# A change to a kernel

A Trainium2 kernel in raw Bass. Each change is traced through the code before it is run; then its result is given, and at the end why.

## The inputs

From the reference program:

~~~python
kernel_name = 'mk_lm_tower_d1_tok_ids1024_r4_c5c45f'
~~~

The reference program's inputs, by name, type and shape:

~~~text
x: int32 [64, 128]
L0_tok_token_table: float32 [12500, 128]
L0_tok_op_table: float32 [10, 128]
L0_tok_var_table: float32 [10, 128]
L0_tok_const_table: float32 [10, 128]
L0_tok_struct_table: float32 [10, 128]
L0_tok_special_table: float32 [12460, 128]
L0_attn_W_qkv: float32 [256, 768]
L0_attn_b_qkv: float32 [768]
L0_attn_W_proj: float32 [256, 256]
L0_attn_b_proj: float32 [256]
L0_ffn_sim_matrix: float32 [256, 16]
L0_ffn_gates: float32 [16]
L0_ffn_q_proj: float32 [16, 256, 128]
L0_ffn_k_proj: float32 [16, 256, 128]
L0_ffn_v_proj: float32 [16, 256, 128]
L0_ffn_o_proj: float32 [16, 128, 256]
~~~

## The kernel

This version passes the check below. Parts that the changes do not touch are left out, as marked.

~~~python
from contextlib import ExitStack
import concourse.bass as bass
from concourse import mybir
F32 = mybir.dt.float32
F32R = mybir.dt.float32r
I32 = mybir.dt.int32
U32 = mybir.dt.uint32
ALU = mybir.AluOpType
ACT = mybir.ActivationFunctionType
AX_X = mybir.AxisListType.X
P = 128
LN_EPS = 1e-5
NORM_EPS = 1e-12
DEN_EPS = 1e-6
MASKED = -1.0e30
P1_STEPS = ["ln1_stats", "ln1_moments", "ln2_stats", "ln2_moments", "roots_in", "roots", "centers", "x1_normed", "x1_turned", "x1_T", "x1_lo", "qk_product", "v_product", "qk_negative", "qk_exp", "v_copied",
            "phi", "phi_q_turned", "kv_product", "phi_q_T", "kv_masked", "attn_sums", "attn_den", "attn_z",
# ... lines 18 to 25 left out
class Tile:
    def __init__(self, c, j=None, turns=None):
        self.c, self.j = c, j
        self.p, self.q = c % 2, c % 4
        self.t = c if j is None else j * 4 + c
        self.half = c // 2 if j is None else j * 2 + c // 2
        self.quarter = c // 4 if j is None else j + c // 4
        self.turns, self.eighth = turns, None
        if turns is not None or j is None:
            self.eighth = c // 8 if j is None else turns + c // 8
    def shift(self, k):
        return Tile(self.c + k, self.j, self.turns)
    @property
    def exists(self):
        return self.j is not None or self.c >= 0
    def inside(self, n):
        return self.j is not None or 0 <= self.c < n
def run(eng, step, first, last, low, high, turn=4):
    for c in range(first, low):
        step(Tile(c))
    with eng.Fori(0, (high + 1 - low) // turn) as j:
        for k in range(turn):
            step(Tile(low + k, j) if turn == 4 else Tile(low + k, j * 2, j))
    for c in range(high + 1, last + 1):
        step(Tile(c))
def build(nc, x_turned, embed, W_qkv, b_qkv, W_proj, b_proj, sim_matrix, gates, q_proj, k_proj, v_proj, o_proj, out):
    T, B = x_turned.shape
    C = embed.shape[1]
# ... lines 54 to 58 left out
    HG = P // D
    G = C // P
    KVW = P + 2
    NUMW = P + HG
    HALF_SCALE = float(HD) ** -0.25
    REGION = (B + 1) * T
    PAIR_TILES = 2 * B + E
    WEIGHTS_FROM, DUMMIES_FROM = 7, 20
    QUAD = 4
    GROUPS = [(t, QUAD) for t in range(0, B - 8, QUAD)] + [(t, 2) for t in range(B - 8, B, 2)]
    N_ROOTS = B + 3
    N_X2, N_RAW = 10, 4
    LAST_STEP = B + 3
    TAIL_STEP = B - 3
    EARLY_TOKENS = B // 2
    EARLY = 2 * EARLY_TOKENS - E
    EARLY_Y = 6
    BIAS_LOW = 32
    OSLOT = E // 2
    POOL_SLOTS = (0, 3, 6)
    DVE_SLOTS = [s for s in range(OSLOT) if s not in POOL_SLOTS]
    N_POOLED = 2 * len(POOL_SLOTS) - 2
    assert T == P and HD == P and C == 2 * P and E == 16 and B == 4 * E and PAIR_TILES % 8 == 0
    assert EARLY <= 2 * EARLY_TOKENS - (E - 1) and EARLY % 24 == 0 and PAIR_TILES - EARLY <= P
    sorted_x = nc.dram_tensor("sorted_x", [E * REGION + E * P, C], F32, kind="Internal").ap()
    sorted_y = nc.dram_tensor("sorted_y", [PAIR_TILES * P, Y], F32, kind="Internal").ap()
    h2_rows = nc.dram_tensor("h2_rows", [B, T, C], F32, kind="Internal").ap()
    with ExitStack() as ctx:
        def sb(name, shape, dt=F32):
            return ctx.enter_context(nc.sbuf_tensor(name, shape, dt))
        def sem(name):
            return ctx.enter_context(nc.semaphore(name))
        def sems(name, n):
            return [sem(f"{name}{i}") for i in range(n)]
        ident = sb("ident", [P, P])
        x1T = sb("x1T", [P, C])
        causal, earlier = x1T[:, 0:P], x1T[:, P:2 * P]
        head_mask = sb("head_mask", [P, P])
        head_of_row = sb("head_of_row", [P, HG])
        ones = sb("ones", [P, P])
        ones_r = sb("ones_r", [P, P], F32R)
        earlier_r = sb("earlier_r", [P, P], F32R)
        ident_r = sb("ident_r", [P, P], F32R)
# ... lines 102 to 108 stand in the diff
        tile_row = sb("tile_row", [P, 1])
        waiter = sb("waiter", [P, 8])
        bias = sb("bias", [P, 3 * C], F32R)
        gate_bias = sb("gate_bias", [P, E])
        gate_tmp = sb("gate_tmp", [P, E])
        ids = sb("ids", [P, B], U32)
        w_attn = sb("w_attn", [P, CH, 3 * C])
        wq = [sb(f"wq_{n}", [P, E, CH, Y], F32R) for n in ("hi", "lo")]
        wo = [sb(f"wo_{n}", [P, E, C], F32R) for n in ("hi", "lo")]
        sim = sb("sim", [P, CH, E])
        sim_sq = sb("sim_sq", [P, CH, E])
        sim_norm = sb("sim_norm", [P, E])
        sim_inv = sb("sim_inv", [P, E])
        simn = sb("simn", [P, CH, E])
        h4 = sb("h4", [P, 4, C])
        h2 = [sb(f"h2_{p}", [P, C]) for p in range(2)]
        stats = sb("stats", [P, 4, 6])
        moments = sb("moments", [P, N_ROOTS, 2, 2])
        roots_in = sb("roots_in", [P, N_ROOTS, 3])
        roots = sb("roots", [P, N_ROOTS, 3])
        centers = sb("centers", [P, N_ROOTS, 2])
        x1 = sb("x1", [P, C])
        x2T = sb("x2T", [P, C])
        qk_neg = sb("qk_neg", [P, 2 * C])
        qk_e = sb("qk_e", [P, 2 * C])
        phi = sb("phi", [P, 2 * C])
        vx = sb("vx", [P, G, KVW])
        pqT = sb("pqT", [P, G, P])
        kvm = sb("kvm", [P, G, NUMW])
        den = sb("den", [P, G, HG])
        zden = sb("zden", [P, G, HG])
        attn = sb("attn", [P, C])
        scaled = sb("scaled", [P, QUAD, E])
        top = sb("top", [P, B, 8])
        top_at = sb("top_at", [P, B, 8], U32)
        energy = sb("energy", [P, QUAD])
        is_one = sb("is_one", [P, QUAD, E])
# ... lines 146 to 164 left out
        before = sb("before", [P, E])
# ... lines 166 to 219 left out
        ps_sums = ps_sumb[:, 0:G * NUMW].rearrange("p (g n) -> p g n", g=G)
        ps_logits = [ps_gate[:, n * QUAD * E:(n + 1) * QUAD * E].rearrange("p (t e) -> p t e", e=E) for n in range(2)]
        ps_rank = ps_sumb[:, G * NUMW:G * NUMW + QUAD * E].rearrange("p (t e) -> p t e", e=E)
        ps_count = ps_sumb[:, G * NUMW + QUAD * E:G * NUMW + QUAD * E + E]
        ps_early = ps_sumb[0:1, G * NUMW + QUAD * E + E:G * NUMW + QUAD * E + E + 2 * EARLY]
# ... lines 225 to 229 left out
        done = {s: sem(s) for s in P1_STEPS + GATE_STEPS + P2_STEPS + DENSE_STEPS + P3_STEPS}
# ... lines 231 to 238 left out
        routed = sem("routed")
        routed_v = sem("routed_v")
        bias_cleared = sem("bias_cleared")
        ids_loaded = sem("ids_loaded")
        inputs_loaded = sem("inputs_loaded")
        attn_loaded = sem("attn_loaded")
        dummies_zeroed = sem("dummies_zeroed")
        ident_ready = sem("ident_ready")
        moments_set = sem("moments_set")
        consts_base = sem("consts_base")
        consts_ready = sem("consts_ready")
        setup_v = sem("setup_v")
        setup_own = sem("setup_own")
        setup_p = sem("setup_p")
        setup_a = sem("setup_a")
        setup_t = sem("setup_t")
        table_v = sem("table_v")
        gate_own = sem("gate_own")
        table_t = sem("table_t")
        tables_ready = sem("tables_ready")
        fill_ready = sem("fill_ready")
        regions_filled = sem("regions_filled")
        pair_loaded = sems("pair_loaded", 8)
        y_stored = sems("y_stored", 4)
        y_stored_early = sems("y_stored_early", EARLY_Y // 2)
        early_v = sem("early_v")
        early_ready = sem("early_ready")
        y_ready = sem("y_ready")
        dense_loaded = sem("dense_loaded")
        dense_product = sem("dense_product")
        dense_added = sem("dense_added")
        dense_stored = sem("dense_stored")
        pairs_placed = sem("pairs_placed")
        y_filled = sem("y_filled")
        pairs_gathered = sems("pairs_gathered", 2)
        h2_loaded = sems("h2_loaded", 2)
        stored = sems("stored", 2)
        o_product = sem("o_product")
# ... lines 277 to 283 stand in the diff
            if g >= 0:
                eng.wait_ge(done[step], g + 1)
        def group_at(last):
            for g, (first, n) in enumerate(GROUPS):
                if first + n - 1 == last:
                    return g
            return None
        def group_of(t):
            return next(g for g, (first, n) in enumerate(GROUPS) if first <= t < first + n)
        def groups_ended(t):
            return sum(first + n - 1 <= t for first, n in GROUPS)
        def scatters_at(step):
            n_late = 2 * (B - 12)
            late = {B - 5: 2, B - 4: 3, B - 3: 3, B - 2: 4, B - 1: 4, B + 1: 4, B + 3: 4}
            if step <= B - 6:
                t = step - 7
                return [(t, n) for n in range(2)] if t >= 0 else []
            from_ = n_late + sum(k for at, k in late.items() if at < step)
            return [(m // 2, m % 2) for m in range(from_, from_ + late.get(step, 0))]
        def rows_before(g):
            return sum(n + 1 for _, n in GROUPS[:g])
        def over_quad(t, n):
            return t[:, :].unsqueeze(1).broadcast_to([P, n, E])
        def over_experts(t, n):
            return t.unsqueeze(2).broadcast_to([P, n, E])
        def weights_at(i):
            n = i - WEIGHTS_FROM
            return [n] if 0 <= n < 3 * E else []
        def o_weight_at(i):
            n = i.c - EARLY - 8
            return 3 * E + n if 0 <= n < E else None
        def scatter_done(eng, t):
            if t >= 0:
                eng.wait_ge(scattered[t % N_X2], 32 * (t // N_X2) + 32)
        def after(eng, step, tile):
            if tile.exists:
                eng.wait_ge(done[step] if isinstance(step, str) else step, tile.t + 1)
# ... lines 321 to 363 left out
        def run1(eng, step, last=TAIL_STEP - 1):
            for c in range(-7, last + 1):
                step(Tile(c))
        def run_early(eng, step, tail):
            for c in range(-2, EARLY):
                tail(c)
                step(Tile(c))
        def run2(eng, step):
            for c in range(EARLY, PAIR_TILES + 1):
                step(Tile(c))
        def run3(eng, step):
            for c in range(-4, B + 1):
                step(Tile(c))
# ... lines 377 to 411 left out
        def weight_lo(dve, n):
            dve.wait_ge(weights_hi, n + 1)
            dve.tensor_tensor(quarter_of((wq[1], wo[1]), n), like(n), quarter_of((wq[0], wo[0]), n).bitcast(F32),
                              ALU.subtract).then_inc(weights_lo, 1)
        block = ctx.enter_context(nc.Block())
        @block.sync
        def _(sp):
# ... lines 419 to 424 left out
            def step1(i):
                if 0 <= i.c - DUMMIES_FROM < E:
                    n = i.c - DUMMIES_FROM
                    if n == 0:
                        sp.wait_ge(consts_ready, N_CONSTS)
                    sp.dma_start(sorted_x[E * REGION + n * P:E * REGION + (n + 1) * P, :], zeros[:, :]
                                 ).then_inc(dummies_zeroed, 16)
                for n in weights_at(i.c):
# ... lines 433 to 459 left out
            after(sp, "h2", Tile(B - 5))
            for c in range(4):
                load_pair(Tile(c))
            step1(Tile(TAIL_STEP - 2))
            step1(Tile(TAIL_STEP - 1))
            after(sp, "kv_product", Tile(B - 1))
            after(sp, "qk_exp", Tile(B - 1))
            for c in range(4, 8):
                load_pair(Tile(c))
            step1(Tile(TAIL_STEP))
            for c in range(EARLY):
# ... lines 471 to 483 left out
                load_pair(Tile(c + 8))
                if c >= 2 and c % 2 == 0:
                    store_pair(Tile(c - 2))
            store_pair(Tile(EARLY - 2))
# ... lines 488 to 525 left out
            def step3(i):
                tile = i.shift(1)
                if tile.inside(B):
                    added_done(sp, tile.shift(-2), DVE_SLOTS[0], 0)
                    sp.dma_start(row_x[:, tile.p, :], h2_rows[tile.t]).then_inc(h2_loaded[tile.p], 16)
                tile = i.shift(-1)
                if tile.inside(B):
                    after(sp, "out_sum", tile)
                    sp.dma_start(out[tile.t], row_x[:, 2 + tile.p, :]).then_inc(stored[tile.p], 16)
            run3(sp, step3)
            for p in range(2):
                sp.wait_ge(stored[p], 16 * (B // 2))
        @block.gpsimd
        def _(pool):
            def offsets(index):
                return bass.IndirectOffsetOnAxis(ap=index, axis=0)
            def gather_rows(tile):
                if tile.inside(B):
                    pool.indirect_dma_start(out=h[tile.c % 8], out_offset=None, in_=embed,
                                            in_offset=offsets(ids[:, tile.c:tile.c + 1])
                                            ).then_inc(rows_gathered[tile.q], 16)
            pool.memset(bias_raw, 0.0).then_inc(bias_cleared, 1)
            pool.memset(ident[:, :], 0.0).then_inc(ident_ready, 1)
            pool.memset(moments[:, :, :, :], 1.0).then_inc(moments_set, 1)
            pool.wait_ge(ident_ready, 1)
            pool.affine_select(out=ident[:, :], in_=ident[:, :], compare_op=ALU.not_equal, fill=1.0, base=0,
                               pattern=[[-1, P]], channel_multiplier=1).then_inc(ident_ready, 1)
            pool.memset(causal, 0.0).then_inc(consts_base, 1)
            pool.memset(head_mask[:, :], 1.0).then_inc(consts_base, 1)
            pool.memset(head_of_row[:, :], 1.0).then_inc(consts_base, 1)
            pool.memset(earlier, 1.0).then_inc(consts_base, 1)
            pool.memset(ones[:, :], 1.0).then_inc(consts_ready, 1)
            pool.memset(minus_half[:, :], -0.5).then_inc(consts_ready, 1)
            pool.wait_ge(ids_loaded, 16)
            gather_rows(Tile(0))
            pool.memset(zeros[:, :], 0.0).then_inc(consts_ready, 1)
            pool.memset(vx[:, :, :], 1.0).then_inc(consts_ready, 1)
# ... lines 563 to 568 stand in the diff
            pool.iota(tile_no[:, :], pattern=[[P, 1]], base=0, channel_multiplier=1,
                      allow_small_or_imprecise_dtypes=True).then_inc(consts_ready, 1)
            pool.iota(tile_row[:, :], pattern=[[P * P, 1]], base=0, channel_multiplier=P,
                      allow_small_or_imprecise_dtypes=True).then_inc(consts_ready, 1)
            pool.iota(region_start[:, :], pattern=[[REGION, E]], base=0, channel_multiplier=0,
                      allow_small_or_imprecise_dtypes=True).then_inc(consts_ready, 1)
            pool.wait_ge(consts_base, 4)
            pool.affine_select(out=causal, in_=causal, compare_op=ALU.is_ge, fill=MASKED, base=0,
                               pattern=[[-1, P]], channel_multiplier=1).then_inc(consts_ready, 1)
            pool.affine_select(out=earlier, in_=earlier, compare_op=ALU.is_ge, fill=0.0, base=-1,
                               pattern=[[1, P]], channel_multiplier=-1).then_inc(consts_ready, 1)
            hm = head_mask[:, :].rearrange("p (h d) -> p h d", d=D)
            pool.affine_select(out=hm, in_=hm, compare_op=ALU.is_ge, fill=0.0, base=0,
                               pattern=[[-D, HG], [0, D]], channel_multiplier=1).then_inc(consts_base, 1)
            pool.affine_select(out=head_of_row[:, :], in_=head_of_row[:, :], compare_op=ALU.is_ge, fill=0.0,
                               base=0, pattern=[[-D, HG]], channel_multiplier=1).then_inc(consts_base, 1)
            pool.wait_ge(consts_base, 6)
            pool.affine_select(out=hm, in_=hm, compare_op=ALU.is_ge, fill=0.0, base=D - 1,
                               pattern=[[D, HG], [0, D]], channel_multiplier=-1).then_inc(consts_ready, 1)
            pool.affine_select(out=head_of_row[:, :], in_=head_of_row[:, :], compare_op=ALU.is_ge, fill=0.0,
                               base=D - 1, pattern=[[D, HG]], channel_multiplier=-1).then_inc(consts_ready, 1)
            pool.wait_ge(consts_ready, N_CONSTS)
            waits_taken = [0]
            def take_wait():
                n = waits_taken[0] % 8
                waits_taken[0] += 1
                pool.tensor_tensor(waiter[:, n:n + 1], ones[:, 0:1], ones[:, 0:1], ALU.add)
            first_gathers = {-5: (1,), -4: (2,), -3: (3, 4)}
            def step1(i):
                row = i.c + 4
                if 0 <= row < N_ROOTS:
                    pool.wait_ge(done["roots_in"], row + 1)
                    pool.tensor_tensor(roots[:, row, :], roots_in[:, row, :], minus_half[:, 0:3], ALU.pow
                                       ).then_inc(done["roots"], 1)
                if i.c == -1:
                    pool.wait_ge(setup_v, 4)
                    pool.tensor_tensor(sim_inv[:, :], sim_norm[:, :], minus_half[:, :], ALU.pow
                                       ).then_inc(setup_p, 1)
                for t in first_gathers.get(i.c, (i.c + 7,) if i.c >= -2 else ()):
                    gather_rows(Tile(t))
# ... lines 609 to 634 left out
            def dense_way():
                def token_tile(t, first):
                    pool.wait_ge(done["dense_moments"], t + 1)
                    pool.tensor_tensor(roots_in[:, 0, 0:1], moments[:, 0, 0, 1:2], eps[:, 0:1], ALU.add
# ... lines 639 to 666 left out
            def step3(i):
                tile = i.shift(4)
                if tile.inside(B):
                    pool.tensor_copy(pair_now[tile.q][:, :],
                                     pair_at[:, bass.ds(tile.t, 1), :].rearrange("p o n -> p (o n)")
                                     ).then_inc(done["pair_picked"], 1)
                    after(pool, "pair_picked", tile)
                    after(pool, "qkv_sum", tile.shift(-2))
                    take_wait()
                    for n in range(2):
                        pool.indirect_dma_start(out=row_y[:, 2 * tile.p + n, :], out_offset=None, in_=sorted_y,
                                                in_offset=offsets(pair_now[tile.q][:, n:n + 1])
                                                ).then_inc(pairs_gathered[tile.p], 16)
                if i.inside(B):
                    for s in POOL_SLOTS:
                        add_part(i, s)
            run3(pool, step3)
        @block.scalar
        def _(act):
            act.dma_start(w_attn[:, :, :], W_qkv.rearrange("(c p) n -> p c n", p=P)).then_inc(attn_loaded, 16)
            act.wait_ge(inputs_loaded, 64)
            act.activation(gate_bias[:, :], gate_tmp[:, :], ACT.Exp, scale=-1.0).then_inc(setup_a, 1)
            act.copy(bias[:, :], bias_raw).then_inc(setup_a, 1)
            act.wait_ge(attn_loaded, 16)
            act.copy(w_attn_s[0], w_attn[:, :, :]).then_inc(setup_a, 1)
            act.wait_ge(consts_ready, N_CONSTS)
            act.copy(earlier_r[:, :], earlier)
            act.copy(ident_r[:, :], ident[:, :])
            act.copy(causal_r[:, :], causal)
            act.copy(ones_r[:, :], ones[:, :]).then_inc(setup_a, 1)
            def second_norm(tile):
                t = tile.c
                scatter_done(act, t - N_X2)
                after(act, "centers", tile.shift(3))
                act.activation(x2[t % N_X2], h2[tile.p][:, :], ACT.Identity, scale=roots[:, t + 3, 1:2],
                               bias=centers[:, t + 3, 1:2]).then_inc(done["x2_normed"], 1)
            def second_turned(tile):
# ... lines 704 to 710 stand in the diff
                    act.activation(qk_neg[:, :], ps_qk[:, :], ACT.Relu, scale=-1.0
                                   ).then_inc(done["qk_negative"], 1)
                    after(act, "qk_negative", tile)
                    after(act, "phi", tile.shift(-1))
                    act.activation(qk_e[:, :], qk_neg[:, :], ACT.Exp, scale=-1.0).then_inc(done["qk_exp"], 1)
                tile = i.shift(4)
                if tile.inside(B):
                    t = tile.c
                    after(act, "x1_turned", tile.shift(-1))
                    after(act, "centers", tile)
                    act.activation(x1[:, :], h[t % 8], ACT.Identity, scale=roots[:, t, 0:1],
                                   bias=centers[:, t, 0:1]).then_inc(done["x1_normed"], 1)
                if i.shift(1).inside(B):
                    second_norm(i.shift(1))
                tile = i.shift(3)
                if tile.inside(B):
                    after(act, "v_product", tile)
                    after(act, "kv_product", tile.shift(-1))
                    act.copy(vx[:, :, 0:P], ps_v[:, 0:C].rearrange("p (g n) -> p g n", g=G)
                             ).then_inc(done["v_copied"], 1)
                tile = i.shift(4)
                if tile.inside(B):
                    after(act, "x1_turned", tile)
                    after(act, "v_product", tile.shift(-1))
                    act.copy(x1T_s[0], ps_x1[:, 0:C]).then_inc(done["x1_T"], 1)
                tile = i.shift(3)
                if tile.inside(B):
                    after(act, "phi_q_turned", tile)
                    after(act, "attn_sums", tile.shift(-1))
                    act.copy(pqT[:, :, :].rearrange("p g t -> p (g t)"), ps_pq[:, 0:C]
                             ).then_inc(done["phi_q_T"], 1)
                if i.shift(1).inside(B):
                    second_turned(i.shift(1))
                for n in weights_at(i.c):
                    weight_hi(act, n)
            run1(act, step1)
            def split_and_copy(i):
                tile = i.shift(2)
                if tile.inside(PAIR_TILES):
                    after(act, "pair_product", tile.shift(-4))
                    after(act, "pair_turned", tile)
                    act.copy(split[tile.q][0][:, :, :].rearrange("p c t -> p (c t)"),
                             ps_turn[tile.p][:, 0:C]).then_inc(done["pair_hi"], 1)
                if i.inside(PAIR_TILES) and i.p:
                    if i.c < EARLY_Y:
                        act.wait_ge(weights_lo, 3 * E)
                    y_landed(act, i)
                    after(act, "pair_copied", i.shift(-1))
                    after(act, "pair_product", i)
# ... lines 760 to 765 stand in the diff
                    second_turned(Tile(B - 2))
                    second_norm(Tile(B - 1))
                if k == 11:
                    second_turned(Tile(B - 1))
            run_early(act, split_and_copy, tail)
            def sorted_way():
                def step2(i):
                    split_and_copy(i)
                    if i.c == EARLY + 1:
                        act.wait_ge(weights_v, 3)
                        act.activation(gates_open[:, :], gap[:, :], ACT.Exp).then_inc(weights_a, 1)
                    if o_weight_at(i) is not None:
                        weight_hi(act, o_weight_at(i))
                run2(act, step2)
            def dense_way():
                act.wait_ge(weights_v, 2)
                act.activation(gates_shifted, gates_shifted, ACT.Exp).then_inc(weights_a, 1)
                for e in range(E):
                    weight_hi(act, 3 * E + e)
                def token_tile(t, first):
                    act.wait_ge(done["dense_turned"], t + 1)
                    act.copy(split[0][0][:, :, :].rearrange("p c t -> p (c t)"), ps_turn[0][:, 0:C]
                             ).then_inc(done["dense_hi"], 1)
                every_tile(act, token_tile)
            branch(act, sorted_way, dense_way)
            def scale_slot(tile, s):
                k = POOL_SLOTS.index(s)
                if k == 0:
                    after(act, "o_weights", tile)
                    added_done(act, tile.shift(-1), DVE_SLOTS[0], 1)
                pooled_done(act, tile.shift(-1), s)
                product_done(act, tile, s)
                part, ps = o_part[k], o_bank(tile, s)
                for j in range(2):
                    e = 2 * s + j
                    act.mul(part[:, j, :], ps[:, j * C:(j + 1) * C], rwo[tile.p][:, e:e + 1]).then_inc(o_scaled, 1)
            def step3(i):
                tile = i.shift(1)
                if tile.inside(B):
                    after(act, "scores_negmax", tile)
                    act.activation(pr[:, :], score, ACT.Exp, bias=sneg[:, 0:1], accum_out=psumm[:, 0:1]
# ... lines 807 to 837 left out
        def _(dve):
# ... lines 839 to 842 left out
            def bias_split():
                dve.wait_ge(setup_a, 2)
                last_row = slice(BIAS_LOW, BIAS_LOW + 1)
                dve.tensor_tensor(bias[last_row, :], bias_raw[last_row, :], bias[last_row, :].bitcast(F32),
# ... lines 847 to 919 left out
            def experts_chosen(g):
# ... lines 921 to 924 left out
                after(dve, "logits_product", Tile(first + n - 1))
# ... lines 926 to 958 left out
                if g:
                    dve.wait_ge(done["earlier_rows"], before - 1)
                    dve.tensor_copy(before_rows[:, 0, :], before_rows[:, GROUPS[g - 1][1], :].bitcast(F32)
                                    ).then_inc(done["earlier_rows"], 1)
                gate_wait(f"is_two {g}")
                dve.tensor_tensor(top_two[:, 0:n, :], is_one[:, 0:n, :], is_two[:, 0:n, :], ALU.add
                                  ).then_inc(gate_own, gate_count("top_two"))
                gate_wait("top_two")
                for t in range(n):
                    if before + t:
                        dve.wait_ge(done["earlier_rows"], before + t)
                    dve.tensor_tensor(before_rows[:, t + 1, :], before_rows[:, t, :].bitcast(F32),
                                      top_two[:, t, :].bitcast(F32), ALU.add).then_inc(done["earlier_rows"], 1)
            def rows_placed(g):
                first, n = GROUPS[g]
                tiles = slice(first, first + n)
                quad_done(dve, "rank_product", g)
                if g == EARLY_GROUP:
                    early_link(dve.tensor_copy(tiles_i[:, :], ps_count))
                if g == EARLY_GROUP + 3:
                    dve.tensor_copy(early_i[0:1, :, :].rearrange("p n t -> p (n t)"), ps_early
                                    ).then_inc(early_ready, 1)
                dve.tensor_tensor(ranks[:, 0:n, :], ps_rank[:, 0:n, :], over_quad(region_start, n), ALU.add
                                  ).then_inc(done["ranks"], 1)
                quad_done(dve, "ranks", g)
                dve.tensor_tensor(picked[:, 0, 0:n, :], ranks[:, 0:n, :], is_one[:, 0:n, :], ALU.mult
                                  ).then_inc(gate_own, gate_count("place_one"))
                dve.tensor_tensor(picked[:, 1, 0:n, :], ranks[:, 0:n, :], is_two[:, 0:n, :], ALU.mult
                                  ).then_inc(gate_own, gate_count("place_two"))
                gate_wait("place_one")
                dve.tensor_reduce(pair_in_x[:, tiles, 0], picked[:, 0, 0:n, :], AX_X, ALU.add)
                gate_wait("place_two")
                dve.tensor_reduce(pair_in_x[:, tiles, 1], picked[:, 1, 0:n, :], AX_X, ALU.add
                                  ).then_inc(gate_own, gate_count("position"))
                gate_wait("position")
                dve.tensor_copy(position_u[:, tiles, :], pair_in_x[:, tiles, :]).then_inc(done["position_index"], 1)
            def centers_formed(row):
# ... lines 996 to 1007 stand in the diff
                                  zden[:, :, :].unsqueeze(3).broadcast_to([P, G, HG, D]), ALU.mult
                                  ).then_inc(done["attn"], 1)
            def residual_added(tile):
                landed_half(dve, h2_stored, tile.shift(-2))
                after(dve, "x2_normed", tile.shift(-2))
                after(dve, "attn", tile)
                dve.tensor_tensor(h2[tile.p][:, :], h[tile.c % 8], attn[:, :], ALU.add).then_inc(done["h2"], 1)
# ... lines 1015 to 1020 stand in the diff
            def root_inputs(row, tile):
                after(dve, "ln1_moments", Tile(min(row, B - 1)))
                after(dve, "ln2_moments", tile)
                dve.tensor_scalar(roots_in[:, row, 0:2], moments[:, row, :, 1], LN_EPS, None, ALU.add)
                dve.tensor_scalar(roots_in[:, row, 2:3], moments[:, row, 1, 1:2], LN_EPS * NORM_EPS / C, None,
                                  ALU.add).then_inc(done["roots_in"], 1)
            def step1(i):
                x1_tile, attn_tile, phi_tile, ln1_tile, stats_tile = [i.shift(n) for n in (4, 2, 3, 5, 6)]
                row = i.c + 4
                if 0 <= row < N_ROOTS:
                    centers_formed(row)
                if i.c == -4:
                    bias_split()
                    dve.wait_ge(consts_ready, N_CONSTS)
                    row_stats(Tile(1), 0)
# ... lines 1036 to 1050 stand in the diff
                                      ).then_inc(done["x1_lo"], 1)
# ... lines 1052 to 1069 stand in the diff
                for back, piece in ((3, rows_placed), (2, rows_counted), (1, experts_numbered), (0, experts_chosen)):
                    g = group_at(i.c - back)
                    if g is not None:
                        piece(g)
                n = 2 * (i.c - EARLY_TOKENS - 3)
                for k in (n, n + 1):
                    if 0 <= k < N_EARLY_OPS:
                        early_table(k)
                if i.c == -5:
                    attn_weights_split()
                if stats_tile.inside(B) and i.c != -5:
                    row_stats(stats_tile, 1 - i.p)
            run1(dve, step1)
            chain = [0]
            def link(ins):
                chain[0] += 1
                ins.then_inc(table_v, 1)
                dve.wait_ge(table_v, chain[0])
            def final_table(n):
                if n == 0:
                    link(dve.tensor_tensor(next_row[:, :], ps_count, region_start[:, :], ALU.add))
                elif n == 1:
                    dve.tensor_copy(fill_i[:, :], next_row[0:1, :]).then_inc(fill_ready, 1)
                    link(dve.tensor_scalar(tiles_i[:, :], ps_count, float(P - 1), None, ALU.add))
                elif n == 2:
                    link(dve.tensor_reduce(third_max[:, :], top[:, :, 2], AX_X, ALU.max))
                elif n == 3:
                    link(dve.tensor_scalar(tiles_i[:, :], tiles_i[:, :], P.bit_length() - 1, None,
                                           ALU.arith_shift_right))
                elif n == 4:
                    link(dve.tensor_copy(tiles_f[:, :], tiles_i[:, :]))
                elif n == 5:
                    link(dve.tensor_tensor(tiles_f[:, :], tiles_f[:, :], used[:, 0:E], ALU.subtract))
                elif n == 6:
                    link(dve.tensor_tensor_scan(tiles_cum[:, :], ones[:, 0:E], tiles_f[:, :], 0.0, ALU.mult, ALU.add))
                elif n == 7:
                    link(dve.tensor_tensor(used_step[:, :], used_step[:, :], tiles_f[:, :], ALU.subtract))
                elif n == 8:
                    link(dve.tensor_tensor(full[:, 0, :], tiles_cum[:, :], tile_no[:, :].broadcast_to([P, E]),
                                           ALU.is_le))
                elif n == 9:
                    link(dve.tensor_tensor(full[:, 1, :], full[:, 0, :], used_step[:, :], ALU.mult))
                elif n == 10:
                    link(dve.tensor_reduce(n_full[:, :], full[:, :, :], AX_X, ALU.add))
                elif n == 11:
                    link(dve.scalar_tensor_tensor(tab_tmp[:, 0:1], n_full[:, 1:2], float(P), row_base[:, :],
                                                  ALU.mult, ALU.add))
                elif n == 12:
                    link(dve.tensor_scalar(tab[:, 0:1], n_full[:, 0:1], float(E - 1), None, ALU.min))
                elif n == 13:
                    link(dve.scalar_tensor_tensor(tab[:, 1:2], n_full[:, 0:1], float(REGION), tab_tmp[:, 0:1],
                                                  ALU.mult, ALU.add))
                elif n == 14:
                    link(dve.tensor_tensor(before[:, :], tiles_cum[:, :], tiles_f[:, :], ALU.subtract))
                elif n == 15:
                    link(dve.scalar_tensor_tensor(y_shift[:, :, 1], before[:, :], float(P), used_row[:, :],
                                                  ALU.mult, ALU.subtract))
                elif n == 16:
                    flat = y_shift[:, :, :].rearrange("p e n -> p (e n)")
                    link(dve.tensor_tensor(y_step[:, :], flat[:, 1:2 * E], flat[:, 0:2 * E - 1], ALU.subtract))
            N_FINAL_OPS = 17
            def split_and_copy(i):
                tile = i.shift(2)
                if tile.inside(PAIR_TILES):
                    after(dve, "pair_hi", tile)
                    hi, lo = [w[:, :, :].rearrange("p c t -> p (c t)") for w in split[tile.q]]
                    dve.tensor_tensor(lo, ps_turn[tile.p][:, 0:C], hi.bitcast(F32), ALU.subtract
                                      ).then_inc(done["pair_lo"], 1)
                if i.inside(PAIR_TILES) and not i.p:
                    y_landed(dve, i)
                    after(dve, "pair_copied", i.shift(-1))
                    after(dve, "pair_product", i)
                    pair, m = y_slot(i)
                    dve.tensor_copy(pair[:, m, :], ps_y[i.c % len(ps_y)][:, 0:Y]).then_inc(done["pair_copied"], 1)
# ... lines 1144 to 1152 stand in the diff
                    experts_chosen(last_group - 1)
                if k == 4:
                    centers_formed(N_ROOTS - 2)
                if k == 7:
                    centers_formed(N_ROOTS - 1)
                    rows_placed(last_group - 2)
                if k == 8:
                    experts_numbered(last_group - 1)
                if k == 9:
                    rows_counted(last_group - 1)
                if k == 13:
                    rows_placed(last_group - 1)
                if k == 15:
                    experts_chosen(last_group)
                if k == 16:
                    experts_numbered(last_group)
                if k == 17:
                    rows_counted(last_group)
                if k == 21:
                    rows_placed(last_group)
                if k >= 22:
                    for n in (2 * (k - 22), 2 * (k - 22) + 1):
                        if n < N_FINAL_OPS:
                            final_table(n)
                if k == 34:
                    dve.wait_ge(table_t, 2)
                    link(dve.tensor_reduce(flag_f[:, :], ps_tables[:, 0:P], AX_X, ALU.max))
                    link(dve.tensor_scalar(flag_i[:, :], flag_f[:, :], 0.0, None, ALU.is_gt))
                    link(dve.tensor_copy(tab_i[0:1, :, :].rearrange("p n t -> p (n t)"), ps_tables[:, P:3 * P]))
                    dve.sem_inc(tables_ready, 1)
            run_early(dve, split_and_copy, tail)
            def routing_part(n):
                buf = (routing[:, :, :], wide[1])[n // 2 % 2]
                numbers = expert_no[:, :].unsqueeze(1).broadcast_to([P, B, E])
                dve.wait_ge(weights_v, 8 + n)
                if n == 4:
                    dve.tensor_tensor(routing[:, :, :], routing[:, :, :], wide[1], ALU.add).then_inc(routed, 1)
# ... lines 1190 to 1219 left out
            def sorted_way():
                def step2(i):
# ... lines 1222 to 1227 left out
                    if o_weight_at(i) is not None:
                        weight_lo(dve, o_weight_at(i))
                run2(dve, step2)
            def dense_way():
                for t in range(B - N_X2, B):
                    scatter_done(dve, t)
                for c in range(EARLY, EARLY + 8):
                    pair_landed(dve, Tile(c))
# ... lines 1236 to 1260 left out
                for e in range(E):
                    weight_lo(dve, 3 * E + e)
# ... lines 1263 to 1358 left out
        def _(pe):
# ... lines 1360 to 1372 left out
            pe.wait_ge(consts_ready, N_CONSTS)
# ... lines 1374 to 1378 left out
            def attn_product(tile, ps, lo, hi, name):
                pe.matmul(ps[:, 0:hi - lo], ones_r[:, :], bias[:, lo:hi], start=True, stop=False)
# ... lines 1381 to 1386 left out
            def rank(g):
                first, n = GROUPS[g]
                pe.wait_ge(done["earlier_rows"], rows_before(g + 1) - 1)
                after(pe, "attn", Tile(min(first + n + 3, B - 1)))
# ... lines 1391 to 1401 left out
            def sums(tile):
# ... lines 1403 to 1406 left out
                for g in range(G):
                    last = pe.matmul(ps_sums[:, g, :], pqT[:, g, :], kvm[:, g, :], start=True, stop=True)
                last.then_inc(done["attn_sums"], 1)
# ... lines 1410 to 1467 left out
            last_tile = Tile(B - 1)
# ... lines 1469 to 1490 left out
            def tail(k):
                if k == 1:
                    sums(last_tile)
                    logits(Tile(B - 3))
                if k == 5:
                    rank(len(GROUPS) - 3)
                if k == 7:
                    second_turn(Tile(B - 2))
                if k == 10:
                    logits(Tile(B - 2))
# ... lines 1501 to 1602 left out
~~~

## The check

Each version is built for the chip and then run in the instruction-level simulator with its race detector on. The run must end, and the outputs must be finite and agree with the reference within bounds. A version can fail by a data race, a semaphore race, a deadlock, NaN or inf, wrong values, a read of memory that it has not written, or a refusal by the build. The simulator fills memory that was never written with NaN and refuses most reads of bytes that still belong to an earlier tile.

## Change 1, to the kernel above

~~~diff
--- before.py
+++ after.py
@@ -102,7 +102,7 @@
         causal_r = sb("causal_r", [P, P], F32R)
         zeros = sb("zeros", [P, C])
         minus_half = sb("minus_half", [P, E])
-        eps = sb("eps", [P, 3])
+        eps = sb("eps", [P, 4])
         expert_no = sb("expert_no", [P, E])
         region_start = sb("region_start", [P, E])
         tile_no = sb("tile_no", [P, 1])
@@ -277,7 +277,7 @@
         o_scaled = sem("o_scaled")
         o_pooled = sem("o_pooled")
         o_added = sem("o_added")
-        N_CONSTS = 16
+        N_CONSTS = 17
         EARLY_GROUP = EARLY_TOKENS // QUAD - 1
         N_EARLY_OPS = 17
         def quad_done(eng, step, g):
@@ -563,6 +563,7 @@
             pool.memset(used[:, E:E + 1], 0.0).then_inc(consts_ready, 1)
             pool.memset(eps[:, 0:2], LN_EPS).then_inc(consts_ready, 1)
             pool.memset(eps[:, 2:3], NORM_EPS).then_inc(consts_ready, 1)
+            pool.memset(eps[:, 3:4], DEN_EPS).then_inc(consts_ready, 1)
             pool.memset(before_rows[:, :, :].bitcast(F32), 0.0).then_inc(consts_ready, 1)
             pool.iota(expert_no[:, :], pattern=[[1, E]], base=0, channel_multiplier=0,
                       allow_small_or_imprecise_dtypes=True).then_inc(consts_ready, 1)
@@ -704,7 +705,14 @@
                 after(act, "x2_turned", tile)
                 after(act, "logits_product", tile.shift(-1))
                 act.copy(x2T[:, :], ps_x2[:, 0:C]).then_inc(done["x2_T"], 1)
+            def denominators(tile):
+                after(act, "attn_sums", tile)
+                after(act, "attn_z", tile.shift(-1))
+                act.activation(den[:, :, :], ps_sums[:, :, P:NUMW], ACT.Identity, bias=eps[:, 3:4]
+                               ).then_inc(done["attn_den"], 1)
             def step1(i):
+                if i.shift(2).inside(B):
+                    denominators(i.shift(2))
                 tile = i.shift(3)
                 if tile.inside(B):
                     after(act, "qk_product", tile)
@@ -760,6 +768,8 @@
                     pair, m = y_slot(i)
                     act.copy(pair[:, m, :], ps_y[i.c % len(ps_y)][:, 0:Y]).then_inc(done["pair_copied"], 1)
             def tail(k):
+                if k == 1:
+                    denominators(Tile(B - 1))
                 if k == 5:
                     second_norm(Tile(B - 2))
                 if k == 8:
@@ -996,12 +1006,10 @@
                 dve.wait_ge(done["roots"], row + 1)
                 dve.scalar_tensor_tensor(centers[:, row, :], moments[:, row, :, 0], -1.0, roots[:, row, 0:2],
                                          ALU.mult, ALU.mult).then_inc(done["centers"], 1)
-            def attention_formed(tile):
-                after(dve, "attn_sums", tile)
-                dve.tensor_scalar(den[:, :, :], ps_sums[:, :, P:NUMW], DEN_EPS, None, ALU.add
-                                  ).then_inc(done["attn_den"], 1)
+            def attention_inverses(tile):
                 after(dve, "attn_den", tile)
                 dve.reciprocal(zden[:, :, :], den[:, :, :]).then_inc(done["attn_z"], 1)
+            def attention_formed(tile):
                 after(dve, "attn_z", tile)
                 dve.tensor_tensor(attn[:, :].rearrange("p (g h d) -> p g h d", g=G, d=D),
                                   ps_sums[:, :, 0:P].rearrange("p g (h d) -> p g h d", d=D),
@@ -1015,6 +1023,7 @@
             def second_stats(tile):
                 after(dve, "h2", tile)
                 dve.bn_stats(stats[:, 2 * tile.p + 1, :], h2[tile.p][:, :]).then_inc(done["ln2_stats"], 1)
+            def second_moments(tile):
                 after(dve, "ln2_stats", tile)
                 dve.bn_aggr(moments[:, tile.c + 3, 1, :], stats[:, 2 * tile.p + 1, :]
                             ).then_inc(done["ln2_moments"], 1)
@@ -1036,15 +1045,13 @@
                     gates_formed()
                 if i.c == 0:
                     gate_columns_scaled()
-                for n in weights_at(i.c - 1):
-                    weight_lo(dve, n)
                 if phi_tile.inside(B):
                     after(dve, "kv_product", phi_tile.shift(-1))
                     after(dve, "qk_exp", phi_tile)
                     dve.scalar_tensor_tensor(phi[:, :], ps_qk[:, :], 0.0, qk_e[:, :], ALU.max, ALU.add
                                              ).then_inc(done["phi"], 1)
                 if attn_tile.inside(B):
-                    attention_formed(attn_tile)
+                    attention_inverses(attn_tile)
                 if x1_tile.inside(B):
                     after(dve, "x1_T", x1_tile)
                     dve.tensor_tensor(x1T_s[1], ps_x1[:, 0:C], x1T_s[0].bitcast(F32), ALU.subtract
@@ -1052,18 +1059,23 @@
                 if ln1_tile.inside(B):
                     after(dve, "ln1_stats", ln1_tile)
                     dve.bn_aggr(moments[:, ln1_tile.c, 0, :], stats[:, 2 * i.p, :]).then_inc(done["ln1_moments"], 1)
-                if attn_tile.inside(B):
-                    residual_added(attn_tile)
                 if phi_tile.inside(B):
                     after(dve, "attn_sums", phi_tile.shift(-1))
                     after(dve, "kv_product", phi_tile)
                     dve.tensor_tensor(kvm[:, :, 0:P], ps_kv[:, :, 0:P],
                                       head_mask[:, :].unsqueeze(1).broadcast_to([P, G, P]), ALU.mult)
+                if attn_tile.inside(B):
+                    residual_added(attn_tile)
+                if phi_tile.inside(B):
                     dve.tensor_tensor(kvm[:, :, P:NUMW], ps_kv[:, :, P:P + 1].broadcast_to([P, G, HG]),
                                       head_of_row[:, :].unsqueeze(1).broadcast_to([P, G, HG]), ALU.mult
                                       ).then_inc(done["kv_masked"], 1)
                 if attn_tile.inside(B):
                     second_stats(attn_tile)
+                for n in weights_at(i.c - 1):
+                    weight_lo(dve, n)
+                if attn_tile.inside(B):
+                    second_moments(attn_tile)
                 row = i.c + 5
                 if 0 <= row < N_ROOTS:
                     root_inputs(row, attn_tile)
@@ -1144,9 +1156,11 @@
             last_group = len(GROUPS) - 1
             def tail(k):
                 if k == 2:
+                    attention_inverses(Tile(B - 1))
                     attention_formed(Tile(B - 1))
                     residual_added(Tile(B - 1))
                     second_stats(Tile(B - 1))
+                    second_moments(Tile(B - 1))
                     root_inputs(N_ROOTS - 1, Tile(B - 1))
                 if k == 3:
                     rows_counted(last_group - 2)
~~~

### Trace

1. Diff inventory.
 - `eps` grows from [P, 3] to [P, 4], 4 bytes per partition.
 - `N_CONSTS` goes from 16 to 17.
 - Pool gains a memset of `eps[:, 3:4]` that increments `consts_ready`.
 - ACT gains `denominators`: waits on `attn_sums` and `attn_z`, reads `ps_sums[:, :, P:NUMW]`, writes `den`, increments `attn_den`. It is called at the head of ACT `step1` for `i.shift(2)`, and at ACT tail k == 1.
 - DVE's `attention_formed` is split: `attention_inverses` keeps the reciprocal (waits `attn_den`, increments `attn_z`), and `attention_formed` keeps the multiply (waits `attn_z`, increments `attn`).
 - `second_stats` is split into `second_stats` and `second_moments`.
 - DVE `step1`: the early `weight_lo` loop is removed from its place, and the call `attention_formed(attn_tile)` becomes `attention_inverses(attn_tile)`.
 - DVE `step1`, second hunk: `residual_added` moves after the first `kvm` multiply; `weight_lo` moves between `second_stats` and `second_moments`.
 - DVE tail k == 2: calls inverses, formed, residual, stats, moments, root inputs.

2. Does the constant count still close? The `consts_ready` increments in Pool's printed order are: `ones`, `minus_half`, `zeros`, `vx` (4); `used`, `eps[0:2]`, `eps[2:3]`, `eps[3:4]`, `before_rows`, `expert_no` (10); `tile_no`, `tile_row`, `region_start` (13); `causal`, `earlier`, the last `hm`, the last `head_of_row` (17). The total equals the new `N_CONSTS = 17`. ACT executes `act.wait_ge(consts_ready, N_CONSTS)` before `run1(act, step1)`, so `eps[:, 3:4]` is written before the first `denominators`.

3. Are the new ACT operands legal? The input is PSUM fp32, the bias is a [P, 1] SBUF operand and the output is SBUF `den` in fp32. The Trainium skill's page on the scalar engine says that ACTIVATE computes func(scale * in + bias), with bias allowed as a per-partition operand, and that SBUF or PSUM operands work. With Identity this gives sum + DEN_EPS, the same value as the old `tensor_scalar`. `den` is [P, G, HG] and the slice `P:NUMW` has HG columns per group, so the shapes match.

4. Can the first `denominators` be reached? ACT `step1` runs from c = -7. `i.shift(2).inside(B)` first holds at c = -2, giving tile 0. It waits for `attn_sums` >= 1; the `attn_z` wait is for tile -1, which does not exist and is skipped by `if tile.exists`.
 Tile 0's sums need `kvm` and `pqT`. At c = -3, DVE's `phi_tile` is tile 0: it makes `phi`, then `kvm[:, :, 0:P]`, then the tail columns with `kv_masked`. No attention work stands between, because `attn_tile` is tile -1. ACT at c = -3 copies `vx` and `pqT` for tile 0. The waits inside `sums` are on lines left out, but everything printed that feeds tile 0 is issued by c = -3. So `attn_sums` can reach 1, `attn_den` can reach 1, and DVE's `attention_inverses` at c = -2 can increment `attn_z` to 1.

5. Does DVE at c = -2 now get through its step? The order with `attn_tile` = tile 0, `phi_tile` = tile 1 and `x1_tile` = tile 2 is:
 - `phi` for tile 1, after `qk_exp` >= 2;
 - `attention_inverses(Tile 0)`;
 - `x1_lo` for tile 2;
 - `ln1_moments` for tile 3;
 - the first `kvm` multiply for tile 1, after `attn_sums` >= 1 and `kv_product` >= 2;
 - `residual_added(Tile 0)`.
 The last holds `after(dve, "attn", tile)`, which is `wait_ge(done["attn"], 1)`. The question is who increments `done["attn"]` before that.

6. The only printed increment is the multiply in `attention_formed`, ending `.then_inc(done["attn"], 1)`. Before the change, `step1` called `attention_formed(attn_tile)`; that line is the one replaced by `attention_inverses(attn_tile)`. Is the call put back later in `step1`? The first `step1` hunk covers old lines 1036 to 1050, line 1051 is the printed `.then_inc(done["x1_lo"], 1)`, and the next hunk covers 1052 to 1069. The following printed lines run from the gate pieces to `row_stats(stats_tile, 1 - i.p)`. All of `step1` is thus visible. The added lines there call only `attention_inverses`, `residual_added`, `weight_lo` and `second_moments`. No `attention_formed` appears.

7. Could an unseen line supply it? The unseen DVE lines are unchanged. Had one incremented `attn` once per tile, the old `step1` call would have added a second increment for each tile, and `attn` >= t + 1 would not have marked tile t in the passing code. The remaining printed call is `attention_formed(Tile(B - 1))` in tail k == 2, reached only after `run1(dve, step1)` returns. DVE's queue is in order, as the skill's memory page says (strict FIFO), so that call stands behind the wait that needs it.

8. What follows at run time? DVE stops at `wait_ge(done["attn"], 1)`. `kv_masked` for tile 1 is issued after it on the same queue, so it never reaches 2. `h2` stays at 0, so `ln2_stats`, later `roots_in` and the tile stores starve. ACT at c = -1 reaches `denominators(Tile 1)` and waits for `attn_sums` >= 2, which needs those kv columns. PE's `rank` waits on `attn` as well. Nothing outside DVE can raise `attn`, so every schedule stops here.

9. Could another fault show before the stop? ACT's new read shares the `ps_sumb` tensor with `ps_rank` and `ps_count`, which DVE reads in `rows_placed`. At c = -2 `group_at(-5)` returns None, so no such read happens yet. DVE's first reciprocal waits for ACT's `attn_den`, so `den` is written first. `den` reuse is guarded by the `attn_z` wait for the previous tile. The moved `weight_lo` keeps its own `weights_hi` wait; `x2`, `h2` and `stats` waits are unchanged. None of these fails by c = -2.

10. Weighing: the constant, the bias operand and the `den` handshake close. The missing `attention_formed(attn_tile)` in DVE `step1` leaves `done["attn"]` at 0 while `residual_added(Tile 0)` needs 1. This is certain on every schedule and comes at the third-from-start steps of attention work, before any PSUM overlap question could arise. The forecast is a hang.

Verdict before the run: it deadlocks (chance of passing: 2 in 100).

### Result

The version deadlocked.

~~~text
DeadlockException: Deadlock detected!
simulate(): machine quiescent with 11 timeline(s) still parked — deadlock:
  Core 0: DVE waits for an instruction of its own.
  The program has branches, so an instruction said to be still to come may never run.
  Core 0: DVE is stuck at I-9091 (TensorTensor, kernel.py:1022): attn (Sem124) is 0 and must be >= 1. DVE I-11744 (TensorTensor, kernel.py:1014) would add 1, but comes 1565 instructions after this wait, on the same engine.
  Core 0: PL is stuck at I-2371 (TensorTensor, kernel.py:602): roots_in (Sem104) is 3 and must be >= 4. DVE I-9100 (TensorScalarPtr, kernel.py:1034) would add 1, but comes 6 instructions after I-9091, where DVE is stuck; 63 more instructions would add to it.
  Core 0: SP is stuck at I-59 (DMACopy, kernel.py:437): h2 (Sem125) is 0 and must be >= 1. DVE I-9091 (TensorTensor, kernel.py:1022) would add 1, but DVE is stuck at it; 63 more instructions would add to it.
  Core 0: ACT is stuck at I-4727 (EventSemaphore, just before kernel.py:711): attn_sums (Sem121) is 1 and must be >= 2. PE I-156
~~~

## Trying a fix

Steps 5 to 7 found this fault: DVE I-9091 is the add of `residual_added(Tile(0))`, needing `attn` 1, while I-11744, 1565 instructions later, matches the tail's `attention_formed`. `step1` must issue that multiply before `residual_added`; after `ln1_moments` keeps it apart from the reciprocal.

~~~diff
--- before.py
+++ after.py
@@ -1060,4 +1060,6 @@
                     after(dve, "ln1_stats", ln1_tile)
                     dve.bn_aggr(moments[:, ln1_tile.c, 0, :], stats[:, 2 * i.p, :]).then_inc(done["ln1_moments"], 1)
+                if attn_tile.inside(B):
+                    attention_formed(attn_tile)
                 if phi_tile.inside(B):
                     after(dve, "attn_sums", phi_tile.shift(-1))
~~~

The call gives one `attn` increment for each of tiles 0 to 62, and the tail gives the 64th. It stands before the wait for `kv_product`, and `attention_inverses` has already raised `attn_z`. Constants and space are unchanged. The early wait of ACT for `attn_sums` could still meet an unprinted order on PE, but the run reached 1 for tile 0. Later use of the shared `ps_sumb` is the remaining risk, so passing is likely. Chance of passing: 90 in 100.

The patched version passed the check.

The pass confirms that the added `attention_formed(attn_tile)` call clears the stall and that no second fault shows in the simulator; the patched version was not run on a chip. The patch cures the fault and adds no wait beyond the function's own. It gives up no part of the change, since two printed operations still stand between the reciprocal and the multiply in all but the last two steps of the loop. The forecast's worry about PE rested on left-out lines. No other call needs mending.

## Why change 1 failed

The deciding rule is that an increment placed behind its own wait on one in-order queue never comes. The code gives the placement, and the Trainium skill's PSUM page calls the VectorE queue strict FIFO. Before the change, the single `attention_formed(attn_tile)` call in `step1` issued the multiply ahead of `residual_added` for each of tiles 0 to 62. A chip would hang too; not run.

The trace in hindsight. The forecast of a hang was right. Steps 5, 6 and 7 decided it, and they hold: `step1` calls `residual_added` but never `attention_formed`. Step 8's predictions for `h2` and `attn_sums` match the message. Step 7 had to argue about left-out DVE lines, and the message names the tail's multiply as the instruction that would raise `attn`. Step 4 leaned on unseen waits in `sums`; the count that `attn_sums` reached bears it out. Step 10 misplaces the stop with "third-from-start steps": it comes at c = -2, the sixth pass of DVE `step1` and the first that calls `residual_added`. The PSUM sharing in step 9 past c = -2 was not reached in the failing run; the patched version keeps that code and passed in the simulator.

To carry over. When a function that ends in a semaphore increment is split in two, check that every old call site still calls both halves, ahead of the wait on that increment on the same in-order engine; a remaining tail call does not serve the loop.
